# A change to a kernel

A Trainium2 kernel in raw Bass. Each change is traced through the code before it is run; then its result is given, and at the end why.

## The inputs

The reference program's inputs, by name, type and shape:

~~~text
x: float32 [4, 64, 128, 128]
L0_conv_w_qkv: float32 [128, 64]
L0_conv_gamma1: float32 [128]
L0_conv_beta1: float32 [128]
L0_conv_pos_relative: float32 [16, 255]
L0_conv_gate_qr: float32 [1]
L0_conv_gate_kr: float32 [1]
L0_conv_gate_v_pos: float32 [1]
L0_conv_gate_v: float32 [1]
L0_conv_gamma_att: float32 [24]
L0_conv_beta_att: float32 [24]
L0_conv_gamma_v: float32 [16]
L0_conv_beta_v: float32 [16]
L1_conv_weight: float32 [64, 64, 3, 3]
L1_conv_pg_weight: float32 [27, 64, 3, 3]
L1_conv_pg_bias: float32 [27]
L2_conv_weight_loc: float32 [64, 64, 3, 3]
L2_conv_weight_L: float32 [64, 64, 9, 9]
L2_conv_bias_loc: float32 [64]
L2_conv_bias_ro: float32 [64]
L2_conv_eps_w: float32 [64, 64, 9]
L2_conv_eps_b: float32 [64]
L3_conv_W1: float32 [64, 64]
L3_conv_b1: float32 [64]
L3_conv_W2: float32 [576, 64]
L3_conv_b2: float32 [576]
L3_conv_alpha: float32 []
~~~

## The kernel

This version passes the check below. Parts that the changes do not touch are left out, as marked.

~~~python
import concourse.bass as bass
from concourse import mybir
from contextlib import ExitStack
import numpy as np
F32 = mybir.dt.float32
BF16 = mybir.dt.bfloat16
I32 = mybir.dt.int32
ALU = mybir.AluOpType
ACT = mybir.ActivationFunctionType
AX = mybir.AxisListType
B, C, H, W = 4, 64, 128, 128
HW = H * W
# ... lines 13 to 15 left out
KK = 9
STEPS = 5
NSEQ = 8
# ... lines 19 to 24 left out
class Steps:
    def __init__(self, eng, sem, start=0):
        self.eng, self.sem, self.start, self.n = eng, sem, start, 0
    def add(self, ins):
        ins.then_inc(self.sem, 1)
        self.n += 1
    def wait(self):
        self.eng.wait_ge(self.sem, self.start + self.n)
    def run(self, ins):
        self.add(ins)
        self.wait()
class Env:
# ... lines 37 to 47 left out
    def settled(self, eng):
        eng.wait_ge(self.loaded, self.loads)
    def sb(self, name, shape, dt=F32):
        return self.ctx.enter_context(self.nc.sbuf_tensor(name, shape, dt))
def load_constants(env, const_dram):
    nc = env.nc
    loaded = env.loaded = env.ctx.enter_context(nc.semaphore("const_loaded"))
    env.loads = 16 * len(const_dram)
    with nc.Block() as block:
        @block.sync
        def _(sp):
            for dst, src in const_dram:
                sp.dma_start(dst, src).then_inc(loaded, 16)
            sp.wait_ge(loaded, 16 * len(const_dram))
def image_stats(env, x):
    nc = env.nc
    here, stated, link = env.sem("half_loaded0"), env.sem("half_stated"), env.sem("stats_chain")
    here1 = env.sem("half_loaded1")
    with (
        nc.sbuf_tensor("st_x", [128, 2, HALF * W], F32) as xs,
        nc.sbuf_tensor("st_s", [128, 16, 6], F32) as st,
        nc.Block() as block,
    ):
# ... lines 71 to 81 left out
        def _(dve):
            c = Steps(dve, link)
            for b in range(B):
# ... lines 85 to 89 left out
                c.wait()
def group_norm(env, layer):
    nc = env.nc
    moments, summed, var_ready, rooted, link = (env.sem(n) for n in ("gn_moments", "gn_summed", "gn_var", "gn_root", "gn_chain"))
    with (
        nc.sbuf_tensor(f"gn_t{layer}", [128, 4, B], F32) as t,
        nc.psum_tensor(f"gn_p{layer}", [128, 2 * B], F32) as ps,
        nc.Block() as block,
    ):
        mean, var = env.mv[:, :, 0], env.mv[:, :, 1]
        @block.vector
        def _(dve):
            c = Steps(dve, link)
# ... lines 103 to 111 left out
            c.run(nc.vector.reciprocal(env.gsc[:, :], t[:, 0, :]))
            c.run(nc.vector.scalar_tensor_tensor(out=env.gsh[:, :], in0=t[:, 1, :], scalar=-1.0, in1=env.gsc[:, :],
# ... lines 114 to 123 left out
def qkv_stats(env, x):
    nc = env.nc
    N = 2048
    ITER = B * HW // N
    PAIRS = HW // N // 2
    loaded = [env.sem("x_loaded0"), env.sem("x_loaded1")]
    normed, projected, rectified, stated, link, rooted = (
        env.sem(n) for n in ("x_normed", "qkv_projected", "qkv_rectified", "qkv_stated", "qkv_chain", "qkv_root"))
    kept = env.sem("stats_kept")
    with (
        nc.sbuf_tensor("qs_x", [64, 2, N], F32) as xs,
        nc.sbuf_tensor("qs_n", [64, 2, N], F32) as xn,
        nc.sbuf_tensor("qs_y", [128, 2, N], F32) as ys,
        nc.sbuf_tensor("qs_st", [128, ITER // 2, 48], F32) as st,
        nc.sbuf_tensor("qs_now", [128, 8, 6], F32) as now,
        nc.psum_tensor("qs_p", [128, 2, N], F32) as ps,
        nc.Block() as block,
    ):
        @block.sync
        def _(sp):
            with sp.Fori(0, B) as b, sp.Fori(0, PAIRS) as g:
                for s in range(2):
                    sp.wait_ge(normed, (b * PAIRS + g) * 2)
                    sp.dma_start(xs[:, s, :], x.rearrange("b c h w -> b c (h w)")[b, :, bass.ds(g * (2 * N) + s * N, N)]
                                 ).then_inc(loaded[s], 16)
        @block.scalar
        def _(act):
            with act.Fori(0, ITER // 2) as i:
                act.wait_ge(stated, i * 8)
                for s in range(2):
                    for q in range(4):
                        act.wait_ge(projected, i * 8 + 4 * s + q + 1)
# ... lines 156 to 158 left out
        def _(pe):
            with pe.Fori(0, ITER // 2) as i:
                for s in range(2):
                    pe.wait_ge(normed, i * 2 + s + 1)
                    pe.wait_ge(rectified, i * 8)
                    for q in range(4):
                        nc.tensor.matmul(ps[:, s, 512 * q:512 * q + 512], env.wqkv[:, :], xn[:, s, 512 * q:512 * q + 512],
                                         start=True, stop=True).then_inc(projected, 1)
        @block.vector
        def _(dve):
            with dve.Fori(0, B) as b, dve.Fori(0, PAIRS) as g:
                i = b * PAIRS + g
                for s in range(2):
                    dve.wait_ge(loaded[s], (i + 1) * 16)
                    dve.wait_ge(projected, i * 8)
                    nc.vector.tensor_scalar(xn[:, s, :], xs[:, s, :], env.gsc[0:64, bass.ds(b, 1)],
                                            env.gsh[0:64, bass.ds(b, 1)], ALU.mult, ALU.add).then_inc(normed, 1)
# ... lines 176 to 183 left out
            nc.vector.bn_aggr(env.tmp[:, 0:2], st[:, :, :].rearrange("p a b -> p (a b)")).then_inc(link, 1)
    eps_added = env.sem("bn1_eps")
    u = env.tmp
    with nc.Block() as block:
        @block.vector
        def _(dve):
            c = Steps(dve, link, 1)
# ... lines 191 to 200 left out
def attention_stats(env, x, posrev, v_dram):
    nc = env.nc
    NG = W // 4
    PER = NG // 2
    img = [env.sem("image_loaded0"), env.sem("image_loaded1")]
    pos_in, tables_made, tables_kept, bc_made, bc_kept, ones_set = (
        env.sem(n) for n in ("pos_loaded", "pos_grams", "pos_kept", "bc_made", "bc_kept", "ones_set"))
    staged, projected, evacuated, affine, grammed, used, v_scaled, v_stored, link, plink = (
        env.sem(n) for n in ("group_staged", "group_projected", "group_evacuated", "qk_affine", "grammed", "grams_used",
                             "v_affine", "v_stored", "grams_chain", "v_chain"))
    v_ready = env.sem("v_evacuated")
    v_stored1 = env.sem("v_stored1")
    with ExitStack() as m:
        sb = lambda n, s, d=F32: m.enter_context(nc.sbuf_tensor(n, s, d))
        xi = sb("as_x", [64, 2, H, W])
        xw = sb("as_w", [64, 2, 2, 4, 128])
        yt = sb("as_y", [128, 2, 2, 4, 66])
        vt = sb("as_v", [128, 2, 4 * HEADS, 9])
        pt = sb("as_pt", [128, 8, HEADS, 128])
        bq = sb("as_bq", [128, 2, 32, 33])
        s66, t66 = sb("as_s66", [128, 66]), sb("as_t66", [128, 66])
        sv, tv = sb("as_sv", [128, 64]), sb("as_tv", [128, 64])
# ... lines 223 to 233 stand in the diff
                sp.dma_start(pt[:, :, h, :], bass.AP(tensor=posrev.tensor, offset=0, ap=[[1, 128], [255, 8], [1, 128]])
                             ).then_inc(pos_in, 16)
            def load_image(b):
                sp.dma_start(xi[:, b % 2, :, :].rearrange("c h w -> c (h w)"), x[b].rearrange("c h w -> c (h w)")
                             ).then_inc(img[b % 2], 16)
            load_image(0)
            for b in range(B):
                if b + 1 < B:
                    if b >= 1:
                        sp.wait_ge(staged, b * PER * 4)
                    load_image(b + 1)
                with sp.Fori(0, PER) as i:
                    for s in range(2):
                        u = (b * PER + i) * 2 + s
                        sp.wait_ge(v_scaled, u + 1)
                        sp.dma_start(v_dram[b, bass.ds(i * 2 + s, 1), :, :].rearrange("o p f -> (o p) f"),
                                     vt[:, s, :, :].rearrange("p a c -> p (a c)")
                                     ).then_inc((v_stored, v_stored1)[s], 16)
            sp.wait_ge(v_stored, 16 * B * PER)
            sp.wait_ge(v_stored1, 16 * B * PER)
        @block.gpsimd
        def _(pool):
            c = Steps(pool, ones_set)
            c.add(nc.gpsimd.memset(vt[:, :, :, 8], 1.0))
            c.add(nc.gpsimd.memset(one[:, :], 1.0))
            c.add(nc.gpsimd.memset(yt[:, :, :, :, :].rearrange("p s k n f -> p (s k n) f")[:, :, 32:66:33], 1.0))
            c.add(nc.gpsimd.memset(acc[:, :, :], 0.0))
            pool.wait_ge(bc_kept, 1)
            with pool.Fori(0, B) as b, pool.Fori(0, PER) as i:
                for s in range(2):
                    u = (b * PER + i) * 2 + s
                    pool.wait_ge(v_ready, u + 1)
                    v = vt[:, s, :, 0:8].rearrange("p (n h) c -> p n h c", n=4)
                    bc = lambda t: t[:, :].rearrange("p (o h c) -> p o h c", o=1, c=8).broadcast_to([128, 4, 8, 8])
                    nc.gpsimd.tensor_tensor(v, v, bc(sv), ALU.mult).then_inc(plink, 1)
                    pool.wait_ge(plink, u + 1)
                    nc.gpsimd.tensor_tensor(v, v, bc(tv), ALU.add).then_inc(v_scaled, 1)
        @block.scalar
        def _(act):
            act.wait_ge(ones_set, 4)
            with act.Fori(0, B) as b:
                if True:
                    with act.Fori(0, PER) as i:
                        for s in range(2):
                            u = (b * PER + i) * 2 + s
# ... lines 279 to 285 stand in the diff
                                if k == 0:
                                    act.wait_ge((v_stored, v_stored1)[s], (b * PER + i) * 16)
                                    nc.scalar.activation(vt[:, s, :, 0:8].rearrange("p (n h) c -> p n h c", n=4),
                                                         src[:, :, 64:128].rearrange("p n (h c) -> p n h c", c=8),
                                                         ACT.Relu).then_inc(v_ready, 1)
        @block.tensor
        def _(pe):
            pe.wait_ge(pos_in, 16 * HEADS)
            pe.wait_ge(ones_set, 4)
            nc.tensor.matmul(pb[:, 0, 0:128], env.s1[:, 0:1].broadcast_to([128, 128]), env.ident[:, :], start=True, stop=True)
            nc.tensor.matmul(pb[:, 0, 128:256], env.t1[:, 0:1].broadcast_to([128, 128]), env.ident[:, :], start=True, stop=True
                             ).then_inc(bc_made, 1)
            for r in range(8):
                if r < 2:
                    pe.wait_ge(bc_kept, 1)
                else:
                    pe.wait_ge(tables_kept, r - 1)
                qk, a0 = r // 4, (r % 4) * 8
                for a in range(8):
                    for j in range(4):
                        p = 4 * (a0 + a) + j
                        w = pt[:, 4 * qk:4 * qk + 4, :, 127 - p].rearrange("p c h -> p (c h)")
                        nc.tensor.matmul(pb[32 * j:32 * j + 32, r % 2, 33 * a:33 * a + 32], w, w, start=True, stop=True,
                                         tile_position=(0, 32 * j))
# ... lines 310 to 335 stand in the diff
            dve.wait_ge(bc_made, 1)
            for src, a, b in ((0, s66, sv), (128, t66, tv)):
                c.add(nc.vector.memset(ones_cols(a[:, :]), 1.0 if src == 0 else 0.0))
                c.add(nc.vector.tensor_copy(a[:, :].rearrange("p (q f) -> p q f", q=2)[:, :, 0:32],
                                            pb[:, 0, src:src + 64].rearrange("p (q f) -> p q f", q=2)))
                c.add(nc.vector.tensor_copy(b[:, :], pb[:, 0, src + 64:src + 128]))
            c.wait()
            nc.vector.memset(env.tmp[:, 15:16], 0.0).then_inc(bc_kept, 1)
            for r in range(8):
                dve.wait_ge(tables_made, r + 1)
                qk, a0 = r // 4, (r % 4) * 8
                nc.vector.tensor_tensor(bq[:, qk, a0:a0 + 8, :], pb[:, r % 2, 0:264].rearrange("p (a f) -> p a f", a=8),
                                        env.same_head[:, :].rearrange("p (o f) -> p o f", o=1).broadcast_to([128, 8, 33]),
# ... lines 349 to 389 stand in the diff
            c.wait()
    attention_scales(env)
def attention_scales(env):
    nc = env.nc
    summed, var_ready, rooted, const_ready, const_made, link = (
        env.sem(n) for n in ("mom_summed", "att_var", "att_root", "att_const", "att_const_bc", "att_chain"))
    count = float(B * W * H * H)
    with ExitStack() as m:
        t = m.enter_context(nc.sbuf_tensor("sc_t", [128, 8, 3], F32))
        ps = m.enter_context(nc.psum_tensor("sc_p", [128, 512], F32))
        block = m.enter_context(nc.Block())
        @block.tensor
        def _(pe):
            nc.tensor.matmul(ps[:, 0:6], env.headsum[:, :], env.mom[:, :, :].rearrange("p a b -> p (a b)"),
                             start=True, stop=True).then_inc(summed, 1)
            pe.wait_ge(const_ready, 1)
            nc.tensor.matmul(ps[:, 16:24], env.tmp[0:8, 0:1].broadcast_to([8, 128]), env.ident[0:8, 0:8],
                             start=True, stop=True).then_inc(const_made, 1)
        @block.scalar
        def _(act):
            act.wait_ge(var_ready, 1)
            nc.scalar.activation(t[:, 4, :], t[:, 3, :], ACT.Sqrt).then_inc(rooted, 1)
        @block.vector
        def _(dve):
            c = Steps(dve, link)
# ... lines 415 to 421 left out
            c.wait()
# ... lines 423 to 441 left out
            c.wait()
            c.add(nc_.tensor_scalar(env.ab[:, 0:2], env.alpha[:, :], env.s1[0:64, 0:1], None, ALU.mult))
            c.add(nc_.tensor_scalar(env.ab[:, 2:4], env.alpha[:, :], env.t1[0:64, 0:1], None, ALU.mult))
            c.wait()
def split_qk(env, x, y1, y2):
    nc = env.nc
    N = 8 * H
    PER = W // 16
    img = [env.sem("image_loaded0"), env.sem("image_loaded1")]
    staged, projected, rectified, scaled, high, rest, middle, low = (
        env.sem(n) for n in ("sp_staged", "sp_projected", "sp_rectified", "sp_scaled", "sp_high", "sp_rest", "sp_middle", "sp_low"))
    stored = [env.sem("parts_stored0"), env.sem("parts_stored1")]
    with ExitStack() as m:
        sb = lambda n, s, d=F32: m.enter_context(nc.sbuf_tensor(n, s, d))
        xi = sb("sp_x", [64, 2, H, W])
        xw = sb("sp_w", [64, 2, N])
# ... lines 458 to 461 left out
        ps = m.enter_context(nc.psum_tensor("sp_ps", [128, 2, N], F32))
        block = m.enter_context(nc.Block())
        @block.sync
        def _(sp):
            def load_image(b):
                sp.dma_start(xi[:, b % 2, :, :].rearrange("c h w -> c (h w)"), x[b].rearrange("c h w -> c (h w)")
                             ).then_inc(img[b % 2], 16)
            load_image(0)
            for b in range(B):
                if b + 1 < B:
                    if b >= 1:
                        sp.wait_ge(staged, b * PER * 2)
                    load_image(b + 1)
                with sp.Fori(0, PER) as i:
                    for s in range(2):
                        u = (b * PER + i) * 2 + s
# ... lines 478 to 484 left out
            for s in range(2):
                sp.wait_ge(stored[s], 48 * B * PER)
        @block.vector
        def _(dve):
            with dve.Fori(0, 2) as bb:
                for par in range(2):
                    b = bb * 2 + par
                    with dve.Fori(0, PER) as i:
                        v = b * PER + i
                        for s in range(2):
                            dve.wait_ge(img[par], (bb + 1) * 16)
                            dve.wait_ge(projected, 2 * v)
                            nc.vector.tensor_scalar(xw[:, s, :].rearrange("c (w h) -> c w h", h=H),
                                                    xi[:, par, :, bass.ds((i * 2 + s) * 8, 8)].rearrange("c h w -> c w h"),
                                                    env.gsc[0:64, bass.ds(b, 1)], env.gsh[0:64, bass.ds(b, 1)],
                                                    ALU.mult, ALU.add).then_inc(staged, 1)
                        for s in range(2):
# ... lines 502 to 504 left out
                            for a in range(2):
                                from_z = z[:, s, :].rearrange("c (w h e) -> c e h w", w=8, e=2) if a else z[:, s, :]
                                nc.vector.tensor_scalar(val[:, s, a, :].rearrange("c (e h w) -> c e h w", w=8, e=2) if a else val[:, s, a, :],
                                                        from_z, env.ab[:, a:a + 1], env.ab[:, 2 + a:3 + a],
                                                        ALU.mult, ALU.add).then_inc(scaled, 1)
                        for s in range(2):
                            dve.wait_ge(scaled, 4 * v + 2 * s + 2)
# ... lines 512 to 516 left out
        def _(pe):
            with pe.Fori(0, B * PER) as v:
                for s in range(2):
                    pe.wait_ge(staged, 2 * v + s + 1)
                    pe.wait_ge(rectified, 2 * v)
                    for n in range(2):
                        last = nc.tensor.matmul(ps[:, s, 512 * n:512 * n + 512], env.wqkv[:, :],
                                                xw[:, s, 512 * n:512 * n + 512], start=True, stop=True)
                    last.then_inc(projected, 1)
        @block.scalar
        def _(act):
            with act.Fori(0, B * PER) as v:
                for s in range(2):
                    act.wait_ge(projected, 2 * v + s + 1)
                    act.wait_ge(scaled, 4 * v)
                    nc.scalar.activation(z[:, s, :], ps[0:64, s, :], ACT.Relu).then_inc(rectified, 1)
                for s in range(2):
                    act.wait_ge(scaled, 4 * v + 2 * s + 2)
# ... lines 535 to 540 left out
        def _(pool):
            with pool.Fori(0, B * PER) as v:
# ... lines 543 to 546 left out
def attention(env, posrev, picks, y1, y2, v_dram, av_d, den_d, vp_d):
    nc = env.nc
    N = NSEQ * H
# ... lines 550 to 562 left out
    GROUPS = ((0, 3), (24, 2), (40, 1))
    PLACES = [4 * (r % 4) + r // 4 for r in range(16)]
    with ExitStack() as m:
        sb = lambda n, s, d=F32: m.enter_context(nc.sbuf_tensor(n, s, d))
# ... lines 567 to 577 left out
        pb = sb("at_pb", [48, 3, 255], BF16)
# ... lines 579 to 584 left out
        pp = lambda n, w: m.enter_context(nc.psum_tensor(n, [128, w, 512], F32))
        pq, ptt, prr, pvv = pp("at_pq", 2), pp("at_pt", 2), pp("at_prr", 2), pp("at_pvv", 2)
        block = m.enter_context(nc.Block())
        rows = lambda y, t0, nt, r0, c: y[t0:t0 + nt, r0:r0 + c * HEADS, :]
        @block.sync
        def _(sp):
# ... lines 591 to 597 left out
            for r0, r1, t in ((0, 24, 0), (24, 40, 1), (40, 48, 2)):
                sp.dma_start(rel[r0:r1, :], pb[r0:r1, t, :]).then_inc(posd, 16)
                sp.dma_start(rel[48 + r0:48 + r1, 1:255], pb[r0:r1, t, 0:254]).then_inc(posd, 16)
# ... lines 601 to 620 left out
            def store(k, s):
                sp.wait_ge(av_out, 4 * k + 4)
                sp.wait_ge(vp_out, 4 * k + 4)
                for j in range(4):
                    src = o1[32 * j:32 * j + 9, s, :, :]
                    every4 = lambda d: d.rearrange("r (a f) p -> r a f p", f=4)[:, :, j, :]
                    sp.dma_start(every4(av_d[bass.ds(k, 1)].rearrange("o c h n p -> (o c) (h n) p")), src[0:8]
                                 ).then_inc(stored[s], 16)
                    sp.dma_start(every4(den_d[bass.ds(k, 1)].rearrange("o h n p -> o (h n) p")), src[8:9]
# ... lines 630 to 647 left out
            with sp.Fori(1, NBLK // 2 - 1) as v:
# ... lines 649 to 657 left out
        def _(pool):
            def place(u, e):
                pool.wait_ge(mt_out, u + 1)
                nc.gpsimd.tensor_tensor(md[:, e, :, :], mt[:, e, :].rearrange("p (o c) -> p o c", o=1).broadcast_to([64, 16, 32]),
                                        own[:, :].rearrange("p (r o) -> p r o", o=1).broadcast_to([64, 16, 32]), ALU.mult
# ... lines 663 to 668 left out
            with pool.Fori(0, 2 * NBLK - 1) as v:
# ... lines 670 to 672 left out
        def stream(eng, work, start, end):
            start()
            work(0, 0, True, False)
            with eng.Fori(0, NBLK // 2 - 1) as v:
# ... lines 677 to 681 left out
        def _(pe):
            def qk(k, s, q, ts):
                for t in ts:
                    n = 16 * k + 4 * q + t
                    if isinstance(n, int) and n < 2:
# ... lines 687 to 690 left out
                    for e in range(4):
                        nh = 16 * q + 4 * t + e
                        c = slice((nh % NSEQ) * H, (nh % NSEQ) * H + H)
                        last = nc.tensor.matmul(pq[:, t % 2, 128 * e:128 * e + 128], kb[96:120, s, nh // NSEQ, c],
                                                aq[96:120, s, nh // NSEQ, c], start=True, stop=True, tile_position=(96, 0))
                    last.then_inc(qk_done, 1)
            def arrivals(k, s, loads=LOADS):
                return 16 * loads * (k // 2 + 1) if isinstance(k, int) else (k - s) * (8 * loads) + 16 * loads
            def transposed_maxima(k, s, q):
                u = 4 * k + q
                pe.wait_ge(maxed, 4 * u + 4)
                if not (isinstance(u, int) and u < 1):
                    pe.wait_ge(subbed, 4 * u - 1)
                nc.tensor.matmul(ptt[0:64, q % 2, 0:128], mx[:, q % 2, :], env.ident[:, :], start=True, stop=True).then_inc(mt_done, 1)
            def spread(k, s, q, t):
                u = 4 * k + q
                pe.wait_ge(placed, u + 1)
                if not (isinstance(u, int) and u < 1 and t < 2):
# ... lines 709 to 711 left out
            def times_v(k, s, q, t):
                u = 4 * k + q
                if t == 0:
                    pe.wait_ge(v_arrived[s], 32 * (k // 2 + 1) if isinstance(k, int) else (k - s) * 16 + 32)
# ... lines 716 to 719 left out
                for j in range(4):
                    nh = 16 * q + 4 * t + j
                    at = ((nh % NSEQ) * HEADS + nh // NSEQ) * 9
                    last = nc.tensor.matmul(pvv[32 * j:32 * j + 9, 0, 128 * t:128 * t + 128], vt[:, s, at:at + 9],
                                            X[:, s, nh // 2, :, nh % 2], start=True, stop=True, tile_position=(0, 32 * j))
                if t == 3:
                    last.then_inc(av_done, 1)
            def times_vpos(k, s, f, half):
# ... lines 728 to 732 left out
                for i in range(4 * half, 4 * half + 4):
                    for j in range(4):
                        p = 32 * j + 8 * f + i
                        last = nc.tensor.matmul(pvv[32 * j:32 * j + 8, 1, 64 * i:64 * i + 64], pv[:, :, 127 - p],
                                                X[:, s, :, p, :], start=True, stop=True, tile_position=(0, 32 * j))
                if half == 1:
                    last.then_inc(vp_done, 1)
            def relative(k, s, r):
# ... lines 741 to 745 left out
                for i in range(4):
                    p = 8 * PLACES[r] + 2 * i
                    last = nc.tensor.matmul(prr[:, r % 2, 128 * i:128 * i + 128], rel[:, 127 - p:255 - p],
                                            a[0:96, s, :, :, p // 2, :].rearrange("c e h n -> c (e h) n"), start=True, stop=True)
                last.then_inc(rel_done, 1)
# ... lines 751 to 813 left out
        def _(dve):
            def work(k, s, first, final):
                for q in range(4):
                    prev = (k, s, q - 1) if q else (k - 1, 1 - s, 3)
                    for t in range(4):
# ... lines 819 to 822 left out
                        for i in range(2):
                            x2 = X[:, s, 8 * q + 2 * t + i, :, :]
                            last = nc.vector.scalar_tensor_tensor(
                                out=x2, in0=pq[:, t % 2, 256 * i:256 * i + 256].rearrange("p (e b) -> p b e", e=2),
                                scalar=env.hconst[:, h:h + 1], in1=x2, op0=ALU.add, op1=ALU.add)
                        last.then_inc(added, 1)
# ... lines 829 to 844 left out
            def combine(k, s, q):
                u = 4 * k + q
                dve.wait_ge(mt_done, u + 1)
                if not (isinstance(u, int) and u < 2):
                    dve.wait_ge(placed, u - 1)
                nc.vector.tensor_reduce(mt[:, q % 2, :], ptt[0:64, q % 2, 0:128].rearrange("p (g c) -> p c g", c=32),
                                        AX.X, ALU.max, negate=True).then_inc(mt_out, 1)
# ... lines 852 to 928 left out
def normalise_attention(env, av_d, den_d, vp_d, zav_d, zvp_d):
    nc = env.nc
    N = 2 * NSEQ * H
    PER = 4
    loaded = [env.sem("nz_loaded0"), env.sem("nz_loaded1")]
    stored = [env.sem("nz_stored0"), env.sem("nz_stored1")]
    den_in, turned, den_out = env.sem("sums_loaded"), env.sem("sums_inverted"), env.sem("sums_stored")
    av_ready, vp_ready, stated, kept, link = (
        env.sem(n) for n in ("nz_av", "nz_vp", "nz_stated", "nz_kept", "nz_chain"))
    summed, var_ready, rooted = env.sem("z_summed"), env.sem("z_var"), env.sem("z_root")
    with ExitStack() as m:
# ... lines 940 to 945 left out
        ps = m.enter_context(nc.psum_tensor("nz_ps", [128, 512], F32))
        block = m.enter_context(nc.Block())
        def load(eng, b, i, s):
            for half in range(2):
                for e in range(2):
                    k = b * 16 + half * 8 + i * 2 + e
                    dst = lambda d: d[64 * half:64 * half + 64, s, e * 1024:e * 1024 + 1024]
                    src = lambda d: d[bass.ds(k, 1)].rearrange("o c h n p -> (o h) c (n p)")
                    eng.dma_start(dst(av), src(av_d)).then_inc(loaded[s], 16)
                    eng.dma_start(dst(vp), src(vp_d)).then_inc(loaded[s], 16)
                    eng.dma_start(dst(den), den_d[bass.ds(k, 1)].rearrange("o h n p -> (o h) (n p)")
                                  .rearrange("h (c f) -> h c f", c=1).broadcast_to([HEADS, VD, NSEQ * H])).then_inc(loaded[s], 16)
# ... lines 958 to 970 left out
        def _(act):
# ... lines 972 to 980 left out
            for s in range(2):
                act.wait_ge(stored[s], 32 * B * PER // 2)
# ... lines 983 to 985 left out
        def _(pool):
            with pool.Fori(0, B * PER // 2) as v:
                for s in range(2):
                    pool.wait_ge(loaded[s], (v + 1) * 12 * 16)
                    nc.gpsimd.tensor_tensor(vp[:, s, :], vp[:, s, :], den[:, s, :], ALU.mult).then_inc(vp_ready, 1)
        @block.vector
        def _(dve):
            dve.wait_ge(den_in, 16)
            nc.vector.reciprocal(inv[:, :, :], inv[:, :, :]).then_inc(turned, 1)
            with dve.Fori(0, B * PER // 2) as v:
                for s in range(2):
                    u = 2 * v + s
                    dve.wait_ge(loaded[s], (v + 1) * 12 * 16)
# ... lines 999 to 1036 left out
def add_attention(env, x, zav_d, zvp_d, x1):
    nc = env.nc
    P = H // 2
    loaded = [env.sem("aa_loaded0"), env.sem("aa_loaded1")]
    stored = [env.sem("aa_stored0"), env.sem("aa_stored1")]
    scaled, mixed, summed, stated, aggregated, kept = (
        env.sem(n) for n in ("aa_scaled", "aa_mixed", "aa_summed", "aa_stated", "aa_aggr", "aa_kept"))
# ... lines 1044 to 1102 left out
def load_padded(sp, xp, x, b, sem, read=None):
    img = x[bass.ds(b, 1)].rearrange("o c h w -> (o c) h w")
# ... lines 1105 to 1118 left out
def convolve(nc, out, weights, xp, row, steps=None):
    for i in range(6):
        ky, kx = i // 3 * 2, i % 3
        last = nc.tensor.matmul(out, weights[:, i, :], xp[:, row + ky:row + ky + 4, kx:kx + W] if isinstance(row, int) else xp[:, bass.ds(row + ky, 4), kx:kx + W], start=(i == 0), stop=(i == 5))
    return last
def deformable(env, x1, pgw, dcw, table, x2, wst, bias, st, gsc2, gsh2, x3):
    nc = env.nc
    G = H // 4
    NP = G // 2
    x_in = [env.sem(f"xp_loaded{q}") for q in range(4)]
    wl, cleared, link, normed = (env.sem(n) for n in ("dcw_loaded", "borders_cleared", "dc_chain", "xp_normed"))
    xt_done, xt_out, t_stored, z_stored = (env.sem(n) for n in ("xt_done", "xt_out", "table_stored", "table_zeroed"))
    next_in, next_normed, piece_turned, piece_out = (
        env.sem(n) for n in ("next_rows_loaded", "next_rows_normed", "piece_turned", "piece_out"))
    conv_done, conv_out, prt_done, mask_out, idx_ready = (
        env.sem(n) for n in ("offsets_done", "offsets_out", "offsets_turned", "mask_out", "indices_ready"))
# ... lines 1135 to 1146 left out
        env.sem(n) for n in ("cv_rows_normed", "cv_done", "cv_out", "x3_stated", "x3_kept"))
    moments, summed, var_ready, rooted, gn_link, gn_ready = (
        env.sem(n) for n in ("x2_moments", "x2_summed", "x2_var", "x2_root", "x2_chain", "x2_scales"))
    edge = env.sem("cv_edge_rows_normed")
    with ExitStack() as m:
# ... lines 1152 to 1163 left out
        base0, base = sb("dc_base0", [128, 4, 2, KK]), sb("dc_base", [128, 4, 2, KK])
# ... lines 1165 to 1176 left out
        ps = m.enter_context(nc.psum_tensor("dc_ps", [128, 5, 512], F32))
# ... lines 1178 to 1180 left out
        def pairs(eng, b, params, consume, early=lambda b: None, late=lambda b: None):
# ... lines 1182 to 1201 left out
        def _(sp):
# ... lines 1203 to 1239 left out
            for b in range(B):
# ... lines 1241 to 1259 left out
                def consume(g, s, i):
# ... lines 1261 to 1269 left out
                    if more and s == 0:
                        last = isinstance(g, int) and g == G - 2
# ... lines 1272 to 1300 left out
        def _(act):
# ... lines 1302 to 1306 left out
            for b in range(B):
# ... lines 1308 to 1318 left out
                def consume(g, s, i):
                    n = b * G + g
                    if b:
# ... lines 1322 to 1324 left out
                        t = nc.scalar.activation(cvx[:, s, :, 1:W + 1], cvx[:, s, :, 1:W + 1], ACT.Identity, bias=gsh2[:, b - 1:b],
                                                 scale=gsc2[:, b - 1:b])
# ... lines 1327 to 1334 left out
                    if more and s == 0:
                        act.wait_ge(next_in, 32 * (b * NP + i + 1))
                        nc.scalar.activation(nxt[:, :, :], nxt[:, :, :], ACT.Identity, bias=env.gsh[:, b + 1:b + 2],
                                             scale=env.gsc[:, b + 1:b + 2]).then_inc(next_normed, 1)
# ... lines 1339 to 1527 left out
def bayes_weights(env, ins, wst, bias):
    nc = env.nc
    loaded, e_ready, e_done, l_done, link = (env.sem(n) for n in ("bw_loaded", "bw_abs", "bw_exp", "bw_ln", "bw_chain"))
    with (
        nc.sbuf_tensor("bw_L", [128, C, KK, KK], F32) as L,
        nc.sbuf_tensor("bw_loc", [128, C, KK], F32) as loc,
        nc.sbuf_tensor("bw_eps", [128, C, KK], F32) as eps,
        nc.sbuf_tensor("bw_low", [128, KK, KK], F32) as low,
        nc.sbuf_tensor("bw_d", [128, C * KK + 1], F32) as d,
        nc.sbuf_tensor("bw_e", [128, C * KK + 1], F32) as e,
        nc.sbuf_tensor("bw_s", [128, C, KK], F32) as acc,
        nc.Block() as block,
    ):
        N = C * KK
# ... lines 1542 to 1585 left out
def convolution(env, x2, x3, wst, bias, st, gsc2, gsh2):
    nc = env.nc
    G = H // 4
    b = B - 1
    x_in = [env.sem(f"cv_x_loaded{q}") for q in range(4)]
    normed, link, conv_done, o_out, stated, kept = (
        env.sem(n) for n in ("cv_x_normed", "cv_chain", "cv_done", "cv_out", "x3_stated", "x3_kept"))
# ... lines 1593 to 1668 left out
def dynamic_filters(env, ins, x3, out):
    nc = env.nc
    CH, GR, R = 4, 4, 8
    N = R // 2 * W
    BANKS, RING, LAG = 5, 15, 6
    GROUPS = [(b, step, g) for b in range(B) for step in range(STEPS) for g in range(GR)]
# ... lines 1675 to 1680 left out
    w_in, normed, link = (env.sem(n) for n in ("df_w_loaded", "df_normed", "df_chain"))
# ... lines 1682 to 1687 left out
    rooted, logged, seeded, checked, scaled, refined, moved, stepout, o_out = (env.sem(n) for n in (
# ... lines 1689 to 1691 left out
    with ExitStack() as m:
# ... lines 1693 to 1702 left out
        py = m.enter_context(nc.psum_tensor("df_py", [128, N], F32))
        pn = m.enter_context(nc.psum_tensor("df_pn", [128, N], F32))
# ... lines 1705 to 1716 left out
        def wait_update(eng, n):
            b, step, g = GROUPS[n // CH]
# ... lines 1719 to 1772 left out
        def _(pe):
            def hid(n):
                b, step, g = GROUPS[n // CH]
# ... lines 1776 to 1784 left out
            def tap(n, k):
# ... lines 1786 to 1790 left out
                if k < 6:
                    p = slice(64 * (k % 2), 64 * (k % 2) + 64)
                    nc.tensor.matmul(pk[:, j % BANKS, :], wp[p, k // 2, :], t[p, n % 2, :], start=True, stop=True,
                                     tile_position=(64 * (k % 2), 0)).then_inc(tapped, 1)
                else:
                    nc.tensor.matmul(pk[:, j % BANKS, :], ws[:, k - 6, :], t[:, n % 2, :], start=True, stop=True).then_inc(tapped, 1)
            def sums(n):
# ... lines 1798 to 1800 left out
                for k in range(6):
                    s = k % 2
                    nc.tensor.matmul(py[64 * s:64 * s + 64, :], pair[:, :], pr[:, (KK * n + k) % RING, :], start=(k < 2), stop=False,
                                     tile_position=(0, 64 * s))
                for s in range(2):
                    last = nc.tensor.matmul(py[64 * s:64 * s + 64, :], env.ident[:, 64 * s:64 * s + 64],
# ... lines 1807 to 1811 left out
                for s in range(2):
                    last = nc.tensor.matmul(pn[64 * s:64 * s + 64, :], pair[:, :], sq[:, (KK * n + s) % RING, :], start=True, stop=True,
                                            tile_position=(0, 64 * s))
# ... lines 1815 to 1828 left out
        def _(act):
# ... lines 1830 to 1869 left out
            for n in range(NC):
                q, c = n // CH, n % CH
                for k in range(KK):
# ... lines 1873 to 1881 left out
                    if q >= 2 and (c, k) == (3, 2):
                        b, step, g = GROUPS[q - 2]
# ... lines 1884 to 1890 left out
            def add(n, into, other, earlier=0):
                pool.wait_ge(squared, KK * n + other + 1)
                if earlier:
                    pool.wait_ge(nadded, 6 * n + earlier)
                a = sq[:, (KK * n + into) % RING, :]
                nc.gpsimd.tensor_tensor(a, a, sq[:, (KK * n + other) % RING, :], ALU.add).then_inc(nadded, 1)
# ... lines 1897 to 1900 left out
            def scale(n):
                q, i = n // CH, n % CH
                pool.wait_ge(seeded, 2 * q + i // 2 + 1)
                pool.wait_ge(yjoined, n + 1)
                y = yr[:, q % 2, i, :]
                nc.gpsimd.tensor_tensor(y, y, inv[:, i, :], ALU.mult).then_inc(scaled, 1)
# ... lines 1907 to 1993 left out
        env = Env(nc, ctx)
        env.vecs = env.sb("vecs", [128, NVEC])
        env.mv = env.sb("mv", [128, B, 2])
        env.gsc = env.sb("gsc", [128, B])
        env.gsh = env.sb("gsh", [128, B])
        env.gavg = env.sb("gavg", [128, 128])
        env.ident = env.sb("ident", [128, 128])
        env.headsum = env.sb("headsum", [128, 128])
        env.same_head = env.sb("same_head", [128, 33])
        env.wqkv = env.sb("wqkv", [64, O2])
        env.s1 = env.sb("s1", [128, 1])
        env.t1 = env.sb("t1", [128, 1])
        env.tmp = env.sb("tmp", [128, 16])
        env.mom = env.sb("mom", [128, 3, 2])
        env.hconst = env.sb("hconst", [128, HEADS])
        env.alpha = env.sb("alpha", [64, 2])
        env.ab = env.sb("ab", [64, 4])
        env.vavg = env.sb("vavg", [128, 128])
        env.zc = env.sb("zc", [128, 3])
        env.coef = env.sb("coef", [128, 3])
# ... lines 2014 to 2092 left out
    pg = np.zeros((128, 6, 32), np.float32)
# ... lines 2094 to 2132 left out
~~~

## The check

Each version is built for the chip and then run in the instruction-level simulator with its race detector on. The run must end, and the outputs must be finite and agree with the reference within bounds. A version can fail by a data race, a semaphore race, a deadlock, NaN or inf, wrong values, a read of memory that it has not written, or a refusal by the build. The simulator fills memory that was never written with NaN and refuses most reads of bytes that still belong to an earlier tile.

## Change 1, to the kernel above

~~~diff
--- before.py
+++ after.py
@@ -223,11 +223,24 @@
         acc = sb("as_acc", [128, 3, 33])
         tm = sb("as_tm", [128, 4, 33])
         one = sb("as_one", [128, 1])
-        py = m.enter_context(nc.psum_tensor("as_py", [128, 2, 512], F32))
-        pg = m.enter_context(nc.psum_tensor("as_pg", [128, 2, 512], F32))
-        pb = m.enter_context(nc.psum_tensor("as_pb", [128, 2, 512], F32))
+        py = m.enter_context(nc.psum_tensor("as_py", [128, 2, 2, 512], F32))
+        pg = m.enter_context(nc.psum_tensor("as_pg", [128, 2, 2, 512], F32))
+        pb = pg[:, 1, :, :]
         block = m.enter_context(nc.Block())
         ones_cols = lambda t: t.rearrange("p (a b) -> p a b", b=33)[:, :, 32]
+        def units(eng, step):
+            for b in range(B):
+                for s in range(2):
+                    step(b, s, s)
+                with eng.Fori(1, PER - 1) as i:
+                    for s in range(2):
+                        step(b, 2 * i + s, s)
+                for s in range(2):
+                    step(b, NG - 2 + s, s)
+        def following(b, g):
+            return (b + 1, 0) if isinstance(g, int) and g == NG - 1 else (b, g + 1)
+        def preceding(b, g):
+            return (b - 1, NG - 1) if isinstance(g, int) and g == 0 else (b, g - 1)
         @block.sync
         def _(sp):
             for h in range(HEADS):
@@ -279,7 +292,7 @@
                             act.wait_ge(grammed, (b * PER + i) * 4)
                             for k in range(2):
                                 act.wait_ge(projected, (b * PER + i) * 4 + 2 * s + k + 1)
-                                src = py[:, k, :].rearrange("p (n f) -> p n f", n=4)
+                                src = py[:, s, k, :].rearrange("p (n f) -> p n f", n=4)
                                 dst = yt[:, s, k, :, :].rearrange("p n (q f) -> p n q f", q=2)[:, :, :, 0:32]
                                 nc.scalar.activation(dst, src[:, :, 0:64].rearrange("p n (q f) -> p n q f", q=2),
                                                      ACT.Relu).then_inc(evacuated, 1)
@@ -310,26 +323,35 @@
                         last = nc.tensor.matmul(pb[32 * j:32 * j + 32, r % 2, 33 * a + 32:33 * a + 33], w, one[:, :],
                                                 start=True, stop=True, tile_position=(0, 32 * j))
                 last.then_inc(tables_made, 1)
-            with pe.Fori(0, B * PER) as v:
-                for s in range(2):
-                    for k in range(2):
-                        pe.wait_ge(staged, v * 4 + 2 * s + k + 1)
-                        if k == 0:
-                            pe.wait_ge(v_ready, v * 2 + s)
-                            pe.wait_ge(evacuated, v * 4 + 2 * s)
-                        for n in range(4):
-                            last = nc.tensor.matmul(py[:, k, 128 * n:128 * n + 128], xw[:, s, k, n, :], env.wqkv[:, :],
-                                                    start=True, stop=True)
-                        last.then_inc(projected, 1)
-                    for k in range(2):
-                        pe.wait_ge(affine, v * 4 + 2 * s + k + 1)
-                        pe.wait_ge(used, v * 2 + s)
-                        for n in range(4):
-                            for q in range(2):
-                                y = yt[:, s, k, n, 33 * q:33 * q + 33]
-                                last = nc.tensor.matmul(pg[32 * n:32 * n + 32, k, 64 * q:64 * q + 33], y[:, 0:32], y,
-                                                        start=True, stop=True, tile_position=(0, 32 * n))
-                        last.then_inc(grammed, 1)
+            def project(b, g, s):
+                u = b * NG + g
+                for k in range(2):
+                    pe.wait_ge(staged, 2 * u + k + 1)
+                    if k == 0 and not (isinstance(u, int) and u < 2):
+                        pe.wait_ge(v_ready, u - 1)
+                        pe.wait_ge(evacuated, 2 * u - 2)
+                    for n in range(4):
+                        last = nc.tensor.matmul(py[:, s, k, 128 * n:128 * n + 128], xw[:, s, k, n, :], env.wqkv[:, :],
+                                                start=True, stop=True)
+                    last.then_inc(projected, 1)
+            def gram(b, g, s):
+                u = b * NG + g
+                for k in range(2):
+                    pe.wait_ge(affine, 2 * u + k + 1)
+                    if k == 0 and not (isinstance(u, int) and u < 2):
+                        pe.wait_ge(used, u - 1)
+                    for n in range(4):
+                        for q in range(2):
+                            y = yt[:, s, k, n, 33 * q:33 * q + 33]
+                            last = nc.tensor.matmul(pg[32 * n:32 * n + 32, s, k, 64 * q:64 * q + 33], y[:, 0:32], y,
+                                                    start=True, stop=True, tile_position=(0, 32 * n))
+                    last.then_inc(grammed, 1)
+            def step(b, g, s):
+                if not (isinstance(g, int) and b * NG + g == B * NG - 1):
+                    project(*following(b, g), 1 - s)
+                gram(b, g, s)
+            project(0, 0, 0)
+            units(pe, step)
         @block.vector
         def _(dve):
             c = Steps(dve, link)
@@ -349,41 +371,55 @@
                                         ALU.mult).then_inc(tables_kept, 1)
             dve.wait_ge(tables_kept, 8)
             dve.wait_ge(ones_set, 4)
-            base, PERU = c.n, 7
-            def unit(b, par, i, s, loaded):
-                    u = (b * PER + i) * 2 + s
-                    g = i * 2 + s
-                    c = Steps(dve, link, base + u * PERU)
-                    dve.wait_ge(img[par], loaded)
-                    dve.wait_ge(projected, (b * PER + i) * 4)
-                    sc = (env.gsc[0:64, bass.ds(b, 1)], env.gsh[0:64, bass.ds(b, 1)], ALU.mult, ALU.add)
-                    nc.vector.tensor_scalar(xw[:, s, 0, :, :], xi[:, par, :, bass.ds(g * 4, 4)].rearrange("c h w -> c w h"),
-                                            *sc).then_inc(staged, 1)
-                    nc.vector.tensor_scalar(xw[:, s, 1, :, :], xi[:, par, bass.ds(g * 4, 4), :], *sc).then_inc(staged, 1)
-                    for k in range(2):
-                        y = yt[:, s, k, :, :]
-                        bc = lambda t: t[:, :].rearrange("p (o f) -> p o f", o=1).broadcast_to([128, 4, 66])
-                        dve.wait_ge(evacuated, u * 2 + k + 1)
-                        c.run(nc.vector.tensor_tensor(y, y, bc(s66), ALU.mult))
-                        nc.vector.tensor_tensor(y, y, bc(t66), ALU.add).then_inc(affine, 1)
-                    dve.wait_ge(grammed, u * 2 + 1)
-                    c.run(nc.vector.tensor_tensor(tm[:, 0, :], pg[:, 0, 64:97], env.same_head[:, :], ALU.mult))
-                    c.run(nc.vector.tensor_tensor(tm[:, 1, :], pg[:, 0, 0:33], tm[:, 0, :], ALU.mult))
-                    c.add(nc.vector.tensor_tensor(acc[:, 0, :], acc[:, 0, :], tm[:, 1, :], ALU.add))
-                    dve.wait_ge(grammed, u * 2 + 2)
-                    for q in range(2):
-                        c.add(nc.vector.tensor_tensor(tm[:, 2 + q, :], pg[:, 1, 64 * q:64 * q + 33],
-                                                      bq[:, q, bass.ds(g, 1), :].rearrange("p a f -> p (a f)"), ALU.mult))
-                    c.wait()
-                    nc.vector.tensor_tensor(acc[:, 1:3, :], acc[:, 1:3, :], tm[:, 2:4, :], ALU.add).then_inc(used, 1)
-                    dve.wait_ge(used, u + 1)
-                    assert c.n == PERU, c.n
-            with dve.Fori(0, 2) as bb:
-                for par in range(2):
-                    with dve.Fori(0, PER) as i:
-                        for s in range(2):
-                            unit(bb * 2 + par, par, i, s, (bb + 1) * 16)
-            c = Steps(dve, link, base + 2 * B * PER * PERU)
+            base, AFFINE, COMBINE = c.n, 2, 5
+            def stage(b, g, s):
+                u = b * NG + g
+                if isinstance(g, int) and g == 0:
+                    dve.wait_ge(img[b % 2], 16 * (b // 2) + 16)
+                if not (isinstance(u, int) and u < 2):
+                    dve.wait_ge(projected, 2 * u - 2)
+                sc = (env.gsc[0:64, b:b + 1], env.gsh[0:64, b:b + 1], ALU.mult, ALU.add)
+                nc.vector.tensor_scalar(xw[:, s, 0, :, :], xi[:, b % 2, :, bass.ds(g * 4, 4)].rearrange("c h w -> c w h"),
+                                        *sc).then_inc(staged, 1)
+                nc.vector.tensor_scalar(xw[:, s, 1, :, :], xi[:, b % 2, bass.ds(g * 4, 4), :], *sc).then_inc(staged, 1)
+            def scale(b, g, s):
+                u = b * NG + g
+                c = Steps(dve, link, base + u * AFFINE + (max(u - 1, 0) if isinstance(u, int) else u - 1) * COMBINE)
+                bc = lambda t: t[:, :].rearrange("p (o f) -> p o f", o=1).broadcast_to([128, 4, 66])
+                for k in range(2):
+                    dve.wait_ge(evacuated, u * 2 + k + 1)
+                    c.add(nc.vector.tensor_tensor(yt[:, s, k, :, :], yt[:, s, k, :, :], bc(s66), ALU.mult))
+                c.wait()
+                for k in range(2):
+                    nc.vector.tensor_tensor(yt[:, s, k, :, :], yt[:, s, k, :, :], bc(t66), ALU.add).then_inc(affine, 1)
+            def combine(b, g, s):
+                u = b * NG + g
+                scaled = min(u + 2, B * NG) if isinstance(u, int) else u + 2
+                c = Steps(dve, link, base + scaled * AFFINE + u * COMBINE)
+                dve.wait_ge(grammed, u * 2 + 1)
+                if not (isinstance(u, int) and u < 1):
+                    dve.wait_ge(used, u)
+                c.add(nc.vector.tensor_tensor(tm[:, 0, :], pg[:, s, 0, 64:97], env.same_head[:, :], ALU.mult))
+                dve.wait_ge(grammed, u * 2 + 2)
+                for q in range(2):
+                    c.add(nc.vector.tensor_tensor(tm[:, 2 + q, :], pg[:, s, 1, 64 * q:64 * q + 33],
+                                                  bq[:, q, bass.ds(g, 1), :].rearrange("p a f -> p (a f)"), ALU.mult))
+                c.wait()
+                c.run(nc.vector.tensor_tensor(tm[:, 1, :], pg[:, s, 0, 0:33], tm[:, 0, :], ALU.mult))
+                c.run(nc.vector.tensor_tensor(acc[:, 0, :], acc[:, 0, :], tm[:, 1, :], ALU.add))
+                nc.vector.tensor_tensor(acc[:, 1:3, :], acc[:, 1:3, :], tm[:, 2:4, :], ALU.add).then_inc(used, 1)
+                assert c.n == AFFINE + COMBINE - 2, c.n
+            def step(b, g, s):
+                if not (isinstance(g, int) and b * NG + g == B * NG - 1):
+                    stage(*following(b, g), 1 - s)
+                scale(b, g, s)
+                if not (isinstance(g, int) and b * NG + g == 0):
+                    combine(*preceding(b, g), 1 - s)
+            stage(0, 0, 0)
+            units(dve, step)
+            combine(B - 1, NG - 1, 1)
+            dve.wait_ge(used, B * NG)
+            c = Steps(dve, link, base + B * NG * (AFFINE + COMBINE))
             mm = env.mom
             c.add(nc.vector.tensor_copy(mm[:, :, 0], acc[:, :, 32]))
             c.add(nc.vector.tensor_reduce(mm[:, :, 1], acc[:, :, 0:32], AX.X, ALU.add))
~~~

### Trace

1. The hunks in order.
- Hunk 1: `py` and `pg` become [128, 2, 2, 512] fp32, four banks each. `pb` becomes the alias `pg[:, 1, :, :]`. It adds the helpers `units`, `following` and `preceding`.
- Hunk 2: ScalarE reads `py[:, s, k, :]`. Its waits are unchanged.
- Hunk 3: the PE loop is split into `project` and `gram`, with `project(u+1)` issued before `gram(u)`. The waits on `v_ready`, `evacuated` and `used` are relaxed by one unit.
- Hunk 4: the DVE `unit` is split into `stage(u+1)`, `scale(u)` and `combine(u-1)`, with new `link` arithmetic (AFFINE 2, COMBINE 5).

Constants: NG = 32, PER = 16, u runs 0..127, and s = u % 2.

2. PSUM space. 4 + 4 banks = 8 × 2 KiB = 16384 B, exactly the per-partition size. The old total was 6 banks. `attention_scales` is called after the ExitStack closes, so its bank does not add. It fits. Each matmul output stays in one bank: `py[:, s, k, 128n:128n+128]` and `pg[32n.., s, k, 64q:64q+33]`.

3. The alias `pb` = `pg[:, 1]`. Can a gram write overtake the table reads? The first write to `pg[:, 1]` is `gram(1)`, which waits on `affine >= 3`. DVE raises `affine` only from instructions issued after `dve.wait_ge(tables_kept, 8)`, and that count is attached to the table reads on completion. `project(0,0,0)` writes `py` and `gram(0)` writes `pg[:, 0]`, both other banks. Closed by the `tables_kept` wait.

4. Index helpers. `units` gives g = 0, 1, then i = 1..14 gives g = 2..29, then g = 30, 31. `following` of g = 29 (symbolic) is 30, and `preceding` of g = 2 is 1. The wraps occur only at the integer values g = 31 and g = 0. The slot `1 - s` equals (u±1) % 2. The last step, b = 3 and g = 31, gives 127 and skips stage and project. `b` is a Python integer, so `b:b + 1` is static.

5. `link` counts. `scale` adds 2. `combine` adds 1 + 2 + 1 + 1 = 5, which matches the assert 2 + 5 − 2 = 5. The order is scale(0), then scale(1), combine(0), scale(2), combine(1), and so on.
- Before scale(u): u scales and max(u−1, 0) combines. This matches the start value.
- Before combine(u): u+2 scales (128 for u = 126 and 127) and u combines. The symbolic trips reach u ≤ 124, so the missing `min` is harmless.
- For u = 0: scale goes from base to base+2, scale(1) to base+4, and combine(0) starts at base + 2·2 = base+4. The final value is base + 128·7.

Each wait equals all increments issued so far, so no wait is ambiguous.

6. Deadlock? PE issues P0, P1, G0, P2, G1. DVE issues St0, St1, Sc0, St2, Sc1, Co0, St3, Sc2, Co1. ScalarE waits for `grammed >= 4i` in both s: u = 0 and 1 need 0, u = 2 and 3 need G1.
- St2 needs `projected >= 2` (P0). P2 needs `staged >= 5`, `v_ready >= 1` and `evacuated >= 2`, all from unit 0.
- G1 needs Sc1, which follows St2 and needs evacuation of unit 1. It is met.
- P3 needs St3, `v_ready >= 2` and `evacuated >= 4`. It is met.
- G2 needs Sc2 (ScalarE unit 2 after G1) and `used >= 1` (Co0). It is met.
- P4 precedes G3 and needs `evacuated >= 6` (unit 2), and St4 needs P2. ScalarE unit 3 needs only G1 and P3, so Sc3 and G3 follow. ScalarE unit 4 then runs.

At image boundaries the load of image b+1 waits on `staged >= b·64`, which is the end of staging for image b−1, the previous owner of that slot. Stage(b+1, 0) comes a whole image later and waits on `img` at 16·(b//2)+16: 16, 16, 32, 32. No cycle forms.

7. Slot reuse across engines.
- `xw[s]`: stage(u) waits on `projected >= 2u−2`, so both halves of P(u−2) are complete.
- `py[s]`: P(u) waits on `evacuated >= 2u−2` (both copies of u−2) and `v_ready >= u−1` (the v copy of u−2).
- `yt[s]`: ScalarE at u = 2i needs G(u−2), `grammed >= 2u−2`, and waits on 4i = 2u. At u = 2i+1 it waits on 4i = 2u−2. Both are covered. The DVE writes of Sc(u−2) precede G(u−2) through `affine`.
- `pg[s]`: G(u) waits on `used >= u−1`, the last instruction of Co(u−2). That instruction is issued after the `c.wait` and `c.run` waits that cover all four `pg` reads. The k = 1 matmuls follow the same wait.
- Bank conflicts: DVE reads `pg[s, 0]` while PE writes `pg[s, 1]` or `pg[1−s]`. ScalarE reads `py[s, k]` while PE writes other banks.

All of these pairs are ordered or in different banks.

8. Same-engine hazards on DVE.
- `scale`: the two multiplies touch disjoint k, then `c.wait()`, then the adds.
- `combine(u)` rewrites `tm` after `used >= u`, which is the last reader of `tm[2:4]`. The readers of `tm[0]` and `tm[1]` were waited on by `c.run`. The `acc[1:3]` update chain is covered by the same wait.
- `tm[1]` reads `tm[0]` after `c.wait()`.
- The removed trailing `dve.wait_ge(used, u + 1)` is replaced by that wait and by the final `used >= 128` before `mm` reads `acc`.
- Each operation has at most one PSUM input, as the Trainium skill's page on PSUM requires. `xw` rewrites by DVE are ordered through P(u−2).

No unordered pair is left here.

9. Semaphore race: can different increments meet one wait? `staged`, `affine` and `used` are raised only by DVE, `projected` and `grammed` only by PE, and `evacuated` and `v_ready` only by ScalarE. The Trainium skill's page on TensorE states that matmuls complete in program order. Back-to-back increments of `staged` and `affine`, waited on one at a time, keep the earlier shape. Now St(u+1) can be in flight right after St0 with no wait between, so four `staged` increments are queued on one FIFO engine. Each engine's queue is in order, and the counts rise from a single source. Each `img` semaphore has one DMA in flight at a time, gated by `staged`, and the first wait at g = 0 precedes all later reads on that queue.

10. Build. There are now four `Fori` loops on PE and on DVE, with more symbolic expressions in each body (`base + (u+2)·2 + u·5`, `bass.ds((g+1)·4, 4)`). Register use is a builder limit that the printed lines do not decide. Symbolic `not (isinstance(...) and ...)` tests short-circuit on `isinstance`, so no symbolic value is tested as a boolean. `max` and `min` run on integers only.

11. Values. The products and sums are the same, and the accumulation order over u is the same. Every gram matmul uses `start=True`, so leftover table data in `pg[:, 1]` is overwritten in the columns read, 0:33 and 64:97.

12. Weighing. No fault was found on the printed lines. The riskiest new access is `gram` rewriting `pg[:, s]` with the relaxed `pe.wait_ge(used, u - 1)`, together with the alias onto `pb`. These are closed by that wait and by `dve.wait_ge(tables_kept, 8)`. The residual risks are a builder limit on registers or on the full PSUM allocation. The forecast is a pass.

Verdict before the run: it passes the check (chance of passing: 80 in 100).

### Result

The version passed the check. It also gave the right result on a Trainium2 chip.

## Why change 1 passed

A near version failed with a data race:

~~~text
PsumBankConflict: PSUM bank conflict (core 0): PE WRITE(as_pg) and the earlier DVE READ(as_pg) both use PSUM bank 4, partitions 0-31, and nothing orders them: the earlier instruction is DVE instruction #288 and engine PE is only synchronized with DVE instructions through #286.
Prior Instruction I-2166 : DVE TensorTensor wait:S[grammed_32]>=1 out=[dt.float32@as_tm_set:[[132, 128], [1, 33]]] in=[dt.float32@as_pg_set+64:[[1024, 128], [1, 33]], dt.float32@same_head_set:[[33, 128], [1, 33]]] op=AluOpType.mult  update:S[grams_chain_36]++1
[cut]
~~~

From that version to this one:

~~~diff
--- before.py
+++ after.py
@@ -225,6 +225,6 @@
         one = sb("as_one", [128, 1])
         py = m.enter_context(nc.psum_tensor("as_py", [128, 2, 2, 512], F32))
-        pg = m.enter_context(nc.psum_tensor("as_pg", [128, 2, 512], F32))
-        pb = m.enter_context(nc.psum_tensor("as_pb", [128, 2, 512], F32))
+        pg = m.enter_context(nc.psum_tensor("as_pg", [128, 2, 2, 512], F32))
+        pb = pg[:, 1, :, :]
         block = m.enter_context(nc.Block())
         ones_cols = lambda t: t.rearrange("p (a b) -> p a b", b=33)[:, :, 32]
@@ -344,5 +344,5 @@
                         for q in range(2):
                             y = yt[:, s, k, n, 33 * q:33 * q + 33]
-                            last = nc.tensor.matmul(pg[32 * n:32 * n + 32, k, 128 * s + 64 * q:128 * s + 64 * q + 33], y[:, 0:32], y,
+                            last = nc.tensor.matmul(pg[32 * n:32 * n + 32, s, k, 64 * q:64 * q + 33], y[:, 0:32], y,
                                                     start=True, stop=True, tile_position=(0, 32 * n))
                     last.then_inc(grammed, 1)
@@ -400,11 +400,11 @@
                 if not (isinstance(u, int) and u < 1):
                     dve.wait_ge(used, u)
-                c.add(nc.vector.tensor_tensor(tm[:, 0, :], pg[:, 0, 128 * s + 64:128 * s + 97], env.same_head[:, :], ALU.mult))
+                c.add(nc.vector.tensor_tensor(tm[:, 0, :], pg[:, s, 0, 64:97], env.same_head[:, :], ALU.mult))
                 dve.wait_ge(grammed, u * 2 + 2)
                 for q in range(2):
-                    c.add(nc.vector.tensor_tensor(tm[:, 2 + q, :], pg[:, 1, 128 * s + 64 * q:128 * s + 64 * q + 33],
+                    c.add(nc.vector.tensor_tensor(tm[:, 2 + q, :], pg[:, s, 1, 64 * q:64 * q + 33],
                                                   bq[:, q, bass.ds(g, 1), :].rearrange("p a f -> p (a f)"), ALU.mult))
                 c.wait()
-                c.run(nc.vector.tensor_tensor(tm[:, 1, :], pg[:, 0, 128 * s:128 * s + 33], tm[:, 0, :], ALU.mult))
+                c.run(nc.vector.tensor_tensor(tm[:, 1, :], pg[:, s, 0, 0:33], tm[:, 0, :], ALU.mult))
                 c.run(nc.vector.tensor_tensor(acc[:, 0, :], acc[:, 0, :], tm[:, 1, :], ALU.add))
                 nc.vector.tensor_tensor(acc[:, 1:3, :], acc[:, 1:3, :], tm[:, 2:4, :], ALU.add).then_inc(used, 1)
~~~

The weak place is `gram(u)` running beside `combine(u-1)`. The original kernel kept them apart with `pe.wait_ge(used, v * 2 + s)`. The change relaxes this to `pe.wait_ge(used, u - 1)`, which covers only `combine(u-2)` and is skipped for u < 2.

The rule comes from the Trainium skill's page "PSUM — Partial Sum Buffer": two engines on one bank × quadrant collide even at disjoint columns. The message agrees with it.

The near version kept `pg` at `[128, 2, 512]` and separated the slots by column, `128 * s`, so both slots of one k shared a bank. I-2166 waits on `grammed` >= 1 and reads `as_pg_set+64` with row step 1024 = 2 × 512. This is the first read of `combine(0)`, in bank 4. The message cuts off the PE write. It is likely `gram(1)` at k = 0, n = 0, columns from 128, which waits only on `affine` >= 3.

Here `[128, 2, 2, 512]` and `pg[.., s, k, ..]` give each slot and k its own bank. A bank is rewritten two units later, which `used >= u - 1` orders.

The two extra banks come from `pb = pg[:, 1, :, :]`, giving 4 + 4 = 8. The alias is safe because `affine` rises only after `dve.wait_ge(tables_kept, 8)`.

The trace in hindsight. Step 7 decided it: `used >= u−1` covers `combine(u−2)`, and the overlapping unit lies in other banks. Step 3 closed the alias.

Step 6 has two false statements, neither changing the outcome:
- "all from unit 0": `staged >= 5` comes from the first instruction of `stage` for unit 2.
- "needs only G1 and P3": ScalarE unit 3 also waits on `v_stored1` >= 16, the store of unit 1, before its v copy and its k = 1 copy.

Step 9 is also wrong that back-to-back increments of `affine` keep the earlier shape. That holds for `staged`, but the old `unit` had the `evacuated` wait and a `c.run` multiply between its two `affine` adds. The outcome is the same, because one in-order engine raises the count.

Step 10 left register use open, and step 12 doubted the full eight-bank allocation. The build accepted both, and the chip run gave the right result.

To carry over. When a PE-to-DVE wait is relaxed so that two units overlap on a PSUM buffer, check that the slot index selects a different bank or quadrant, not different columns of the same bank × quadrant. If an alias frees the banks, find the wait that ends the old reads before the first new write.
